# Prologue rework: layer-norm statistics and normalisation moved to the Vector engine, low-part subtraction and zero fills interleaved on GpSimd, third query block's projection deferred into block 0

A Trainium2 kernel in raw Bass, reviewed for correctness before it was run.

## The reference

~~~python
import numpy as np
import jax
import jax.numpy as jnp
def _softmax(x, axis=-1):
    return jax.nn.softmax(x, axis=axis)
def _gelu(x):
    return jax.nn.gelu(x, approximate=True)
def _silu(x):
    return jax.nn.silu(x)
def _sigmoid(x):
    return jax.nn.sigmoid(x)
def _layernorm(x, axis=-1, eps=1e-05):
    m = jnp.mean(x, axis=axis, keepdims=True)
    v = jnp.var(x, axis=axis, keepdims=True)
    return (x - m) / jnp.sqrt(v + eps)
def _scatter_add(tgt, idx, src, axis=0):
    return tgt.at[idx].add(src)
def _segment_sum(src, seg, n):
    return jax.ops.segment_sum(src, seg, n)
kernel_name = 'mk_prb_d1_jaxref_r8_5d4ddb'
def setup_inputs(seed: int=0):
    np.random.seed(seed)
    _w = jnp.asarray
    def _L0_attn_setup():
        import jax, jax.numpy as jnp
        import numpy as np
        B, S, D = (2, 256, 128)
        H, DH = (16, 64)
        SCALE = DH ** (-0.5)
        key = jax.random.key(seed)
        ks = jax.random.split(key, 5)
        def w(k, shape):
            return jax.random.normal(k, shape, dtype=jnp.float32) * 0.02
        return {'x': jax.random.normal(ks[0], (B, S, D), dtype=jnp.float32), 'Wq': w(ks[1], (D, H * DH)), 'Wk': w(ks[2], (D, H * DH)), 'Wv': w(ks[3], (D, H * DH)), 'Wo': w(ks[4], (H * DH, D)), 'bo': jnp.zeros((D,), dtype=jnp.float32)}
    _L0_attn_in = _L0_attn_setup()
    def _L0_ffn_setup():
        import jax, jax.numpy as jnp
        import numpy as np
        B, T, D, E = (4, 128, 128, 8)
        HD = 4 * D
        key = jax.random.key(seed)
        k1, k2, k3, k4 = jax.random.split(key, 4)
        std = 0.5 * D ** (-0.5)
        bound = 3.0 ** 0.5 * std
        x = jax.random.normal(k1, (B, T, D), dtype=jnp.float32)
        router_w = jax.random.normal(k2, (E, D), dtype=jnp.float32) * 0.02
        expert_fc = jax.random.uniform(k3, (E, D, HD), dtype=jnp.float32, minval=-bound, maxval=bound)
        expert_proj = jax.random.normal(k4, (E, D, HD), dtype=jnp.float32) * 0.02
        return {'x': x, 'router_w': router_w, 'expert_fc': expert_fc, 'expert_proj': expert_proj}
    _L0_ffn_in = _L0_ffn_setup()
    _d = {'L0_attn_x': _L0_attn_in['x'], 'L0_attn_Wq': _L0_attn_in['Wq'], 'L0_attn_Wk': _L0_attn_in['Wk'], 'L0_attn_Wv': _L0_attn_in['Wv'], 'L0_attn_Wo': _L0_attn_in['Wo'], 'L0_attn_bo': _L0_attn_in['bo'], 'L0_ffn_router_w': _L0_ffn_in['router_w'], 'L0_ffn_expert_fc': _L0_ffn_in['expert_fc'], 'L0_ffn_expert_proj': _L0_ffn_in['expert_proj']}
    _x0 = _d['L0_attn_x']
    _d['L0_attn_x'] = jax.random.normal(jax.random.fold_in(jax.random.key(seed), 1), (1, 2048, 128), dtype=_x0.dtype)
    del _x0
    return _d
def reference(L0_attn_x, L0_attn_Wq, L0_attn_Wk, L0_attn_Wv, L0_attn_Wo, L0_attn_bo, L0_ffn_router_w, L0_ffn_expert_fc, L0_ffn_expert_proj):
    def _L0_attn_ref(x, Wq, Wk, Wv, Wo, bo):
        import jax, jax.numpy as jnp
        import numpy as np
        B, S, D = (2, 256, 128)
        H, DH = (16, 64)
        SCALE = DH ** (-0.5)
        b, s, _ = x.shape
        q = (x @ Wq).reshape(b, s, H, DH)
        k = (x @ Wk).reshape(b, s, H, DH)
        v = (x @ Wv).reshape(b, s, H, DH)
        scores = jnp.einsum('bqhd,bkhd->bhqk', q, k) * SCALE
        attn = jax.nn.softmax(scores, axis=-1)
        out = jnp.einsum('bhqk,bkhd->bqhd', attn, v).reshape(b, s, H * DH)
        return out @ Wo + bo
    def _L0_ffn_ref(x, router_w, expert_fc, expert_proj):
        import jax, jax.numpy as jnp
        import numpy as np
        B, T, D, E = (4, 128, 128, 8)
        HD = 4 * D
        logits = jnp.einsum('btd,ed->bte', x, router_w)
        probs = jax.nn.softmax(logits, axis=-1)
        expert_ids = jnp.argmax(probs, axis=-1)
        mask = jax.nn.one_hot(expert_ids, E, dtype=x.dtype)
        h = jnp.einsum('btd,edh->ebth', x, expert_fc)
        h = jnp.square(jax.nn.relu(h))
        out_e = jnp.einsum('ebth,edh->ebtd', h, expert_proj)
        output = jnp.einsum('ebtd,bte->btd', out_e, mask)
        return output
    x = L0_attn_x
    xn = _layernorm(x, axis=-1)
    x = x + _L0_attn_ref(xn, L0_attn_Wq, L0_attn_Wk, L0_attn_Wv, L0_attn_Wo, L0_attn_bo) + _L0_ffn_ref(xn, L0_ffn_router_w, L0_ffn_expert_fc, L0_ffn_expert_proj)
    return x
_drawn_inputs = setup_inputs
def setup_inputs(seed=0):
    import zlib
    import numpy as np
    out = dict(_drawn_inputs(seed))
    spreads = {'L0_attn_bo': (0.0, 0.316)}
    factors = {'L0_attn_Wq': 8.0, 'L0_attn_Wk': 8.0, 'L0_attn_Wv': 8.0, 'L0_attn_Wo': 8.0}
    for name, (base, spread) in spreads.items():
        noise = np.random.default_rng([zlib.crc32(name.encode()), seed]).standard_normal(out[name].shape)
        drawn = base * np.exp(spread * noise) if base else spread * noise
        out[name] = jnp.asarray(drawn.astype(out[name].dtype))
    for name, factor in factors.items():
        out[name] = (out[name] * factor).astype(out[name].dtype)
    return out
~~~

## The kernel before

This version passed the check below.

Parts that the change does not touch are left out, as marked.

~~~python
from contextlib import ExitStack
import numpy as np
import concourse.bass as bass
from concourse import mybir
F32 = mybir.dt.float32
F32R = mybir.dt.float32r
U32 = mybir.dt.uint32
I32 = mybir.dt.int32
ALU = mybir.AluOpType
ACT = mybir.ActivationFunctionType
AX = mybir.AxisListType
S, D, H, DH = 2048, 128, 16, 64
E, HD = 8, 512
P = 128
NT = S // P
QB = 512
JB = S // QB
TB = QB // P
PAIRS = H // 2
NB = PAIRS * JB
NC = HD // P
SCALE = DH ** -0.5
EPS = 1e-5
class Lin:
    def __init__(self, off, coef=0, i=None):
        self.off, self.coef, self.i = off, (coef if i is not None else 0), i
    def __add__(self, k):
# ... lines 28 to 39 left out
    def times(self, a, r=0):
        assert self.i is None or a * self.off + r >= 1
        return self.place(a, r)
def wait(eng, sem, value):
    if isinstance(value, int) and value <= 0:
        return
    eng.wait_ge(sem, value)
def address(eng, value):
    return value if isinstance(value, int) else eng.snap(value)
LEAD = 4
UNITS = 16
RING = 4
AT_DEN, AT_KV, AT_Q, AT_WO, AT_NM, AT_T = 2, (4, 10), 6, 8, 12, 13
AT_TOK, AT_UP, AT_DOWN = 5, 7, 11
LOOP = 8
TURNS = (NB - 1) // LOOP
TILES = LOOP * TURNS
assert TILES >= NT + E - 1
AT_LOGIT, AT_RANK = 2, 5
BACK = (4, 5, 6, 7)
def layer(nc, x, wq, wk, wv, wo, bo, router_wT, fc, projT, out):
    with ExitStack() as ctx:
        def sb(name, shape, dt=F32):
            return ctx.enter_context(nc.sbuf_tensor(name, shape, dt))
        def sem(name):
            return ctx.enter_context(nc.semaphore(name))
        def bank(name, n=1):
            return ctx.enter_context(nc.psum_tensor(name, [P, n * QB], F32))
        Y = sb("Y", [P, NT, D])
# ... lines 69 to 75 left out
        V = [sb(f"V{k}", [P, NT, P]) for k in range(2)]
        qhi, qlo, khi, klo = (sb(n, [P, QB], F32R) for n in ("qhi", "qlo", "khi", "klo"))
        wraw = [sb(f"wraw{k}", [P, 3, P]) for k in range(2)]
        whi = [sb(f"whi{k}", [P, 2, P], F32R) for k in range(2)]
        wlo = [sb(f"wlo{k}", [P, 2, P], F32R) for k in range(2)]
        wo_s = [sb(f"wo{k}", [P, D]) for k in range(2)]
        EX = [[sb(f"ex{h}{k}", [P, QB]) for k in range(RING)] for h in range(2)]
        acc = [[sb(f"acc{h}{k}", [P, QB]) for k in range(2)] for h in range(2)]
        xn = V[1]
        total_x, minus_mean, var, std, rstd, shift = (
            sb(n_, [P, NT]) for n_ in ("total_x", "minus_mean", "var", "std", "rstd", "shift"))
        bob, eps = sb("bob", [P, D]), sb("eps", [P, 1])
        rw = sb("rw", [P, E])
        pick, mask, total, cum, place = (sb(n_, [P, E, NT]) for n_ in ("pick", "mask", "total", "cum", "place"))
        top, slot = sb("top", [P, NT]), sb("slot", [P, NT], U32)
        tiles_of, end, start_ = (sb(n_, [P, E]) for n_ in ("tiles_of", "end", "start"))
        past, owner, owner_i = sb("past", [P, TILES, E]), sb("owner", [P, TILES]), sb("owner_i", [P, TILES], I32)
        before_p, gate = sb("before_p", [P, P]), sb("gate", [P, E, NT])
        falling, tokens_in, tile_no, one_e = (
            sb(n_, [P, k]) for n_, k in (("falling", E), ("tokens_in", NT), ("tile_no", TILES), ("one_e", E)))
        tok, tokT, w1, w2 = sb("tok", [P, D]), sb("tokT", [P, P]), sb("w1", [P, HD]), sb("w2", [P, NC, D])
        up, hid, res = sb("up", [P, NC * P]), sb("hid", [P, NC * P]), sb("res", [P, D])
        sorted_x = nc.dram_tensor("sorted_x", (TILES * P, D), F32, kind="Internal").ap()
        sorted_y = nc.dram_tensor("sorted_y", (TILES * P, D), F32, kind="Internal").ap()
# ... lines 100 to 102 left out
        MB = [bank(f"MB{k}", 2) for k in range(2)]
        SB = [bank(f"SB{h}") for h in range(2)]
        OB, XB = bank("OB"), bank("XB")
        t_s, t_m, t_pv, t_q, t_k, t_v, t_den, t_wo, t_nm = (
            sem(f"t_{n}") for n in ("s", "m", "pv", "q", "k", "v", "den", "wo", "nm"))
        a_e, a_o, a_q, a_k, a_w, a_v, a_nm = (sem(f"a_{n}") for n in ("e", "o", "q", "k", "w", "v", "nm"))
        v_m, v_nm, v_q, v_k, v_w, v_a, v_rd, v_y = (
            sem(f"v_{n}") for n in ("m", "nm", "q", "k", "w", "a", "rd", "y"))
        g_a, g_on, g_c = sem("g_a"), sem("g_on"), sem("g_c")
        d_x, d_c = [sem(f"d_x{j}") for j in range(JB)], sem("d_c")
        v_ln, v_mean, v_rs, v_sh, a_xn, a_sq, a_std, t_x, a_x, v_lo, g_y, g_i = (sem(n_) for n_ in (
            "v_ln", "v_mean", "v_rs", "v_sh", "a_xn", "a_sq", "a_std", "t_x", "a_x", "v_lo", "g_y", "g_i"))
        a_q0 = sem("a_q0")
        d_zero, t_lg, t_rk, v_r, v_mask, v_slot, v_own, d_sort = (
            sem(n_) for n_ in ("d_zero", "t_lg", "t_rk", "v_r", "v_mask", "v_slot", "v_own", "d_sort"))
        d_tile, t_tok, t_up, t_down, a_tok, a_up, a_res, g_hid, d_res, d_back, v_back = (
            sem(n_) for n_ in ("d_tile", "t_tok", "t_up", "t_down", "a_tok", "a_up", "a_res", "g_hid", "d_res", "d_back", "v_back"))
        d_q, d_nm = ([sem(f"d_{n}{k}") for k in range(JB)] for n in ("q", "nm"))
        d_k, d_w, d_wo = ([sem(f"d_{n}{k}") for k in range(2)] for n in ("k", "w", "wo"))
        d_k0 = [sem(f"d_k0{c}") for c in range(JB)]
        d_out = sem("d_out")
        QD, KD = 6 * 16, 6 * 16
        def unit(n, kt):
            g = UNITS + kt + LEAD
            return n + g // UNITS, g % UNITS
        def added(n, kt):
            return n.times(NT - 1, max(kt, 1))
        def kv_jobs(n):
            j = n % JB
            return [("k" if j < 2 else "v", n // JB + 1, 2 * (j % 2) + c) for c in range(2)]
        def schedule(eng, first, block, last):
            first()
            block(Lin(0))
            with eng.Fori(0, TURNS) as i:
                for b in range(1, LOOP + 1):
                    block(Lin(b, LOOP, i))
            for n in range(1 + LOOP * TURNS, NB):
                block(Lin(n))
            last()
        def before(n, limit):
            return n.i is not None or n.off < limit
        def q_ready(eng, m):
            wait(eng, d_q[m % JB], (m // JB).times(QD, QD))
        BETWEEN = {1: ("v", 0), 3: ("v", 1), 5: ("v", 2), 7: ("v", 3), 9: ("q", 1), 12: ("q", 2)}
        START = [SB[0], SB[1], OB, XB]
        TX = [MB[j % 2][:, j // 2 * QB:(j // 2 + 1) * QB] for j in range(JB)]
        ORDER = list(range(0, UNITS, 2)) + list(range(1, UNITS, 2))
        def k_ready(eng, pair):
            wait(eng, d_k[pair % 2], (pair // 2).times(JB * KD, JB * KD))
        def chunk(a, j):
            return a[:, j * TB:(j + 1) * TB, :]
        def over(a, n):
            return a.unsqueeze(2).to_broadcast([P, a.shape[1], n])
        def under(a, n):
            return a.unsqueeze(1).to_broadcast([P, n, a.shape[1]])
        def has_tile(n):
            return n.i is not None or 0 < n.off <= TILES
        with nc.Block() as block:
            @block.sync
            def _(sp):
# ... lines 163 to 167 left out
                def load_wo(pair):
                    rows = bass.ds(address(sp, pair.place(P)), P)
                    if pair.i is not None or pair.off:
                        wait(sp, t_wo, pair.times(JB, 1 - JB))
                    sp.dma_start(wo_s[pair % 2][:, :], wo[rows, :]).then_inc(d_wo[pair % 2], 16)
                def copy(dst, src, s):
                    sp.dma_start(dst.bitcast(F32), src.bitcast(F32)).then_inc(s, 16)
                def spread_q(m):
                    k = m % JB
                    wait(sp, v_q, m.times(1, 1))
# ... lines 178 to 199 left out
                def place_max(m):
                    k = m % JB
                    wait(sp, a_nm, m.times(1, 1))
                    wait(sp, g_c, 1)
                    for h in range(2):
                        copy(Q2[k][h][maxrow[h], :], mrow[h * TB:(h + 1) * TB, :], d_nm[k])
                def load_tile(r):
                    e = sp.value_load(owner_i[0:1, bass.ds(r.place(1), 1)], min_val=0, max_val=E - 1)
                    sp.dma_start(tok[:, :], sorted_x[bass.ds(r.place(P), P), :]).then_inc(d_tile, 16)
                    sp.dma_start(w1[:, :], fc[bass.ds(e, 1), :, :].rearrange("e d h -> d (e h)")).then_inc(d_tile, 16)
                    sp.dma_start(w2[:, :, :], projT[bass.ds(e, 1), :, :].rearrange("e (c p) d -> p (e c) d", p=P))\
                      .then_inc(d_tile, 16)
                def store_tile(r):
                    wait(sp, a_res, r.times(1, 1))
                    sp.dma_start(sorted_y[bass.ds(r.place(P), P), :], res[:, :]).then_inc(d_res, 16)
                def first():
                    xv = x.rearrange("o (t p) d -> p (o t) d", p=P)
                    for j in range(JB):
                        sp.dma_start(chunk(Y, j), chunk(xv, j)).then_inc(d_x[j], 16)
                    load_w(Lin(0))
                    sp.dma_start(rw[:, :], router_wT).then_inc(d_c, 16)
                    sp.dma_start(bob[:, :], bo.rearrange("(o d) -> o d", o=1).to_broadcast([P, D])).then_inc(d_c, 16)
                    for c in range(JB):
                        spread_k0(c)
                        if c == 0:
                            spread_q0()
                    load_w(Lin(1))
                    load_wo(Lin(0))
                    sp.wait_ge(g_i, 1)
                    sp.dma_start(sorted_x.rearrange("(r p) d -> p r d", p=P), under(res[:, :], TILES)).then_inc(d_res, 16)
                    for c in range(JB):
                        sp.wait_ge(d_k0[c], 32)
                    sp.wait_ge(v_k, JB)
                    sp.sem_inc(d_k[0], JB * KD)
                    for m in (1, 2):
                        spread_q(Lin(m))
                    place_max(Lin(0))
                def one(n):
                    pair = n // JB
                    if has_tile(n):
                        sp.wait_ge(d_sort, 16 * NT)
                        sp.wait_ge(v_own, 1)
                        load_tile(n - 1)
                    if n % JB == 1:
                        if before(n, NB - 2 * JB):
                            load_w(pair + 2)
                        if before(n, NB - JB):
                            load_wo(pair + 1)
                    spread = kv_jobs(n) if before(n, NB - JB) and n % JB < 2 else [None, None]
                    if spread[0]:
                        spread_k(*spread[0][1:])
                    if before(n, NB - 3):
                        spread_q(n + 3)
                    if spread[1]:
                        spread_k(*spread[1][1:])
                    if has_tile(n):
                        store_tile(n - 1)
                    if before(n, NB - 1):
                        place_max(n + 1)
                def last():
                    ov = out.rearrange("o (t p) d -> p (o t) d", p=P)
                    for j in range(JB):
                        sp.wait_ge(v_y, NB - JB + j + 1)
                        sp.dma_start(ov[:, j * TB:(j + 1) * TB, :], Y[:, j * TB:(j + 1) * TB, :]).then_inc(d_out, 16)
                    sp.wait_ge(d_out, 16 * JB)
                schedule(sp, first, one, last)
            @block.gpsimd
            def _(pool):
                def add(n, kt):
                    a = acc[1][n % 2]
                    wait(pool, a_e, n.times(2 * NT, 2 * kt + 2))
                    if kt == 1:
                        src = EX[1][0]
                    else:
                        wait(pool, g_a, n.times(NT - 1, kt - 1))
                        src = a
                    pool.tensor_tensor(a[:, :], src[:, :], EX[1][kt % RING][:, :], ALU.add).then_inc(g_a, 1)
                def normalise(n):
                    wait(pool, v_rd, n.times(1, 1))
                    wait(pool, a_o, n.times(1, 1))
                    pool.tensor_tensor(on[:, :], osb[:, :], rd[:, :], ALU.mult).then_inc(g_on, 1)
                def square(r):
                    wait(pool, a_up, r.times(1, 1))
                    pool.tensor_tensor(hid[:, :], up[:, :], up[:, :], ALU.mult).then_inc(g_hid, 1)
                def indexed(k):
                    return bass.IndirectOffsetOnAxis(ap=slot[:, k:k + 1], axis=0)
                def sort_tokens(ks):
                    pool.wait_ge(v_slot, 1)
                    pool.wait_ge(d_res, 16)
                    for k in ks:
                        pool.indirect_dma_start(sorted_x, indexed(k), xn[:, k, :], None).then_inc(d_sort, 16)
                def fetch_results(ks):
                    pool.wait_ge(d_res, 16 * (TILES + 1))
                    pool.wait_ge(t_pv, NT * (NB - JB))
                    for k in ks:
                        pool.indirect_dma_start(V[0][:, k, :], None, sorted_y, indexed(k)).then_inc(d_back, 16)
                def first():
                    pool.memset(res[:, :], 0.0).then_inc(g_i, 1)
                    pool.memset(eps[:, :], EPS).then_inc(g_i, 1)
                    pool.memset(ident[:, :], 0.0).then_inc(g_i, 1)
                    pool.wait_ge(g_i, 3)
                    pool.affine_select(out=ident[:, :], in_=ident[:, :], compare_op=ALU.not_equal, fill=1.0,
                                       base=0, pattern=[[-1, P]], channel_multiplier=1).then_inc(g_i, 1)
                    pool.memset(ones[:, :], 1.0).then_inc(g_i, 1)
                    pool.wait_ge(g_i, 5)
                    pool.affine_select(out=before_p[:, :], in_=ones[:, :], compare_op=ALU.is_gt, fill=0.0,
                                       base=0, pattern=[[1, P]], channel_multiplier=-1)
                    pool.memset(one_e[:, :], 1.0)
                    pool.memset(gate[:, :, 1:NT], 1.0)
                    pool.memset(gate[:, :, 0:1], 0.0)
                    for a, n, step, base in ((falling, E, -1, E), (tokens_in, NT, P, 0), (tile_no, TILES, 1, 0)):
                        ins = pool.iota(a[:, :], [[step, n]], base=base, channel_multiplier=0,
                                        allow_small_or_imprecise_dtypes=True)
                    ins.then_inc(g_i, 1)
                    pool.wait_ge(g_i, 6)
                    ins = []
                    for h in range(2):
                        for k in range(2):
                            pool.memset(K2[k][h][other[h], :].bitcast(F32), 0.0)
                        for k in range(JB):
                            ins.append(pool.memset(Q2[k][h][other[h], :].bitcast(F32), 0.0))
                    ins[-1].then_inc(g_c, 1)
                    pool.wait_ge(g_c, 1)
                    for h in range(2):
                        for k in range(2):
                            ins = pool.memset(K2[k][h][maxrow[h], :].bitcast(F32), 1.0)
                    ins.then_inc(g_c, 1)
                    pool.wait_ge(g_c, 2)
                    pool.wait_ge(d_c, 32)
                    for j in range(JB):
                        pool.wait_ge(a_xn, j + 1)
                        pool.tensor_tensor(chunk(Y, j), chunk(Y, j), under(bob[:, :], TB), ALU.add).then_inc(g_y, 1)
                def one(n):
                    for kt in range(1, NT):
                        add(n, kt)
                        if kt == 5 and not (n.i is None and n.off == 0):
                            normalise(n - 1)
                        if kt == AT_UP + 1 and has_tile(n):
# ... lines 338 to 344 left out
            def _(act):
                def exps(n, kt):
                    for h in range(2):
                        wait(act, t_s, n.times(2 * NT, 2 * kt + h + 1))
                        old = (n, kt - RING) if kt >= RING else (n - 1, kt - RING + NT)
                        if n.i is not None or n.off > 0 or kt >= RING:
                            wait(act, t_pv, old[0].times(NT, old[1] + 1))
                            wait(act, (v_a, g_a)[h], added(*old))
                        act.activation(EX[h][kt % RING][:, :], SB[h][:, :], ACT.Exp).then_inc(a_e, 1)
                def split_w(pair):
                    k = pair % 2
                    wait(act, d_w[k], (pair // 2).times(48, 48))
                    wait(act, t_q, pair.times(JB, -JB))
                    act.activation(whi[k][:, :, :], wraw[k][:, 0:2, :], ACT.Copy).then_inc(a_w, 1)
                def high_q(m, XB=XB):
                    wait(act, t_q, m.times(1, 1))
                    if before(m, 1) and m.i is None:
                        pass
                    else:
                        q_ready(act, m - 1)
                    act.activation(qhi[:, :], XB[:, :], ACT.Copy, scale=SCALE).then_inc(a_q, 1)
                def kv(kind, pair, c, XB=XB):
                    if kind == "k":
# ... lines 368 to 378 left out
                def max_rows(m):
                    wait(act, t_nm, m.times(1, 1))
                    if not (m.i is None and m.off == 0):
                        old = m - 1
                        wait(act, d_nm[old % JB], (old // JB).times(32, 32))
                    act.activation(mrow[:, :], XB[0:UNITS // 2, 0:P], ACT.Copy).then_inc(a_nm, 1)
                def take_o(n):
                    wait(act, t_pv, n.times(NT, NT))
                    act.activation(osb[:, :], OB[:, :], ACT.Copy).then_inc(a_o, 1)
                def root(j):
                    act.wait_ge(v_mean, j + 1)
                    for k in range(j * TB, (j + 1) * TB):
                        ins = act.activation(EX[1][j][:, k % TB * D:(k % TB + 1) * D], Y[:, k, :], ACT.Square,
                                             bias=minus_mean[:, k:k + 1], accum_out=var[:, k:k + 1])
                    ins.then_inc(a_sq, 1)
                    act.wait_ge(a_sq, j + 1)
                    c = slice(j * TB, (j + 1) * TB)
                    act.activation(std[:, c], var[:, c], ACT.Sqrt, bias=eps[:, 0:1], scale=1.0 / D).then_inc(a_std, 1)
                def rows(j):
                    act.wait_ge(v_sh, j + 1)
                    for k in range(j * TB, (j + 1) * TB):
                        ins = act.activation(xn[:, k, :], Y[:, k, :], ACT.Identity, bias=shift[:, k:k + 1],
                                             scale=rstd[:, k:k + 1])
                    ins.then_inc(a_xn, 1)
                def turned(j):
                    q = slice(j * QB, (j + 1) * QB)
                    act.wait_ge(t_x, j + 1)
                    act.activation(xhi[:, q], TX[j], ACT.Copy)
                    act.activation(xT[:, q], TX[j], ACT.Copy).then_inc(a_x, 1)
                def high_k0(c):
                    act.wait_ge(t_k, c + 1)
                    for h in range(2):
                        ins = act.activation(K1[0][h][own[h], c * QB:(c + 1) * QB], START[c][own[h], :], ACT.Copy)
                    ins.then_inc(a_k, 1)
                def high_q0():
                    act.wait_ge(t_q, 1)
                    for h in range(2):
                        ins = act.activation(Q1[0][h][own[h], :], SB[0][own[h], :], ACT.Copy, scale=SCALE)
                    ins.then_inc(a_q, 1)
                    act.wait_ge(a_q, 1)
                    for h in range(2):
                        ins = act.activation(Q2[0][h][own[h], :], Q1[0][h][own[h], :], ACT.Copy)
                    ins.then_inc(a_q0, 1)
                def copy_tokens(r):
                    wait(act, t_tok, r.times(1, 1))
# ... lines 424 to 427 left out
                def take_result(r):
                    wait(act, t_down, r.times(1, 1))
                    wait(act, d_res, r.times(16, 16))
                    act.activation(res[:, :], XB[:, 0:D], ACT.Copy).then_inc(a_res, 1)
                def first():
                    act.wait_ge(g_i, 2)
                    act.activation(std[:, 0:1], eps[:, 0:1], ACT.Sqrt)
                    for s_ in range(JB + 3):
                        if s_ < JB:
                            root(s_)
                        if s_ == 1:
                            split_w(Lin(0))
                        if 1 <= s_ < JB + 1:
                            rows(s_ - 1)
                        if 2 <= s_ < JB + 2:
                            turned(s_ - 2)
                        if s_ >= 3:
                            high_k0(s_ - 3)
                            if s_ == 3:
                                high_q0()
                    for u in range(UNITS):
# ... lines 449 to 455 left out
                def one(n):
                    for kt in range(NT):
                        exps(n, kt)
                        if has_tile(n):
# ... lines 460 to 463 left out
                            if kt == AT_DOWN:
                                take_result(n - 1)
                        if kt == 0 and not (n.i is None and n.off == 0):
                            take_o(n - 1)
                        if kt == 1 and n % JB == 0 and before(n, NB - JB):
                            split_w(n // JB + 1)
                        if kt in AT_KV and before(n, NB - JB):
                            kv(*kv_jobs(n)[AT_KV.index(kt)])
                        if kt == AT_Q and before(n, NB - 3):
                            high_q(n + 3)
                        if kt == AT_T and before(n, NB - 1):
                            max_rows(n + 1)
                schedule(act, first, one, lambda: take_o(Lin(NB - 1)))
            @block.vector
            def _(dve):
                def maxima(m, i, u=None):
                    u = i if u is None else u
                    wait(dve, t_m, m.times(UNITS, i + 1))
                    dve.tensor_reduce(mx[:, m % 2, u:u + 1], MB[i % 2][:, :], AX.X, ALU.max).then_inc(v_m, 1)
                def minus_max(m):
                    wait(dve, v_m, m.times(UNITS, UNITS))
                    wait(dve, t_nm, m.times(1, -1))
                    dve.tensor_reduce(nm[:, m % 2, :], mx[:, m % 2, :].rearrange("p (a b) -> p a b", b=2), AX.X,
                                      ALU.max, negate=True).then_inc(v_nm, 1)
                def add(n, kt):
                    a = acc[0][n % 2]
                    wait(dve, a_e, n.times(2 * NT, 2 * kt + 1))
                    if kt == 1:
                        src = EX[0][0]
                    else:
                        wait(dve, v_a, n.times(NT - 1, kt - 1))
                        src = a
                    dve.tensor_tensor(a[:, :], src[:, :], EX[0][kt % RING][:, :], ALU.add).then_inc(v_a, 1)
                def low_w(pair):
                    k = pair % 2
                    wait(dve, a_w, pair.times(1, 1))
                    dve.tensor_tensor(wlo[k][:, :, :], wraw[k][:, 0:2, :], whi[k][:, :, :], ALU.subtract).then_inc(v_w, 1)
                def means(j):
                    c = slice(j * TB, (j + 1) * TB)
                    dve.wait_ge(d_x[j], 16)
                    dve.tensor_reduce(total_x[:, c], chunk(Y, j), AX.X, ALU.add).then_inc(v_ln, 1)
                    dve.wait_ge(v_ln, j + 1)
                    dve.tensor_scalar(minus_mean[:, c], total_x[:, c], -1.0 / D, None, ALU.mult).then_inc(v_mean, 1)
                def scales(j):
                    c = slice(j * TB, (j + 1) * TB)
                    dve.wait_ge(a_std, j + 1)
                    dve.reciprocal(rstd[:, c], std[:, c]).then_inc(v_rs, 1)
                    dve.wait_ge(v_rs, j + 1)
                    dve.tensor_tensor(shift[:, c], minus_mean[:, c], rstd[:, c], ALU.mult).then_inc(v_sh, 1)
                def low_x(j):
                    q = slice(j * QB, (j + 1) * QB)
                    dve.wait_ge(a_x, j + 1)
                    dve.tensor_tensor(xlo[:, q], xT[:, q], xhi[:, q], ALU.subtract).then_inc(v_lo, 1)
                def low_k0(c):
                    q = slice(c * QB, (c + 1) * QB)
                    dve.wait_ge(a_k, c + 1)
                    for h in range(2):
                        ins = dve.tensor_tensor(K2[0][h][own[h], q], START[c][own[h], :], K1[0][h][own[h], q], ALU.subtract)
                    ins.then_inc(v_k, 1)
                def low_q0():
                    dve.wait_ge(a_q, 1)
                    for h in range(2):
                        ins = dve.scalar_tensor_tensor(out=qlo[own[h], :], in0=SB[0][own[h], :], scalar=SCALE,
                                                       in1=Q1[0][h][own[h], :], op0=ALU.mult, op1=ALU.subtract)
                    ins.then_inc(v_q, 1)
                routed = [0]
                def step(ins):
                    routed[0] += 1
                    ins.then_inc(v_r, 1)
                    dve.wait_ge(v_r, routed[0])
                def choose():
                    logit = XB[:, 0:NT * E].rearrange("p (t e) -> p e t", e=E)
                    by_tile = logit.rearrange("p e t -> p t e")
                    dve.wait_ge(t_lg, 1)
                    dve.wait_ge(g_i, 6)
                    step(dve.tensor_reduce(top[:, :], by_tile, AX.X, ALU.max))
                    step(dve.tensor_tensor(pick[:, :, :], logit, under(top[:, :], E), ALU.is_equal))
                    step(dve.tensor_tensor(pick[:, :, :], pick[:, :, :], over(falling[:, :], NT), ALU.mult))
                    step(dve.tensor_reduce(top[:, :], pick[:, :, :].rearrange("p e t -> p t e"), AX.X, ALU.max))
                    dve.tensor_tensor(mask[:, :, :], pick[:, :, :], under(top[:, :], E), ALU.is_equal).then_inc(v_mask, 1)
                def rank():
                    earlier = XB[:, 0:NT * E].rearrange("p (e t) -> p e t", e=E)
# ... lines 546 to 566 left out
                def take_back(j):
                    dve.wait_ge(d_back, 16 * NT)
                    dve.wait_ge(v_y, NB - JB)
                    dve.tensor_tensor(chunk(Y, j), chunk(Y, j), chunk(V[0], j), ALU.add).then_inc(v_back, 1)
                def low_q(m, XB=XB):
                    wait(dve, a_q, m.times(1, 1))
                    dve.scalar_tensor_tensor(out=qlo[:, :], in0=XB[:, :], scalar=SCALE, in1=qhi[:, :],
                                             op0=ALU.mult, op1=ALU.subtract).then_inc(v_q, 1)
                def low_k(pair, c, XB=XB):
                    wait(dve, a_k, pair.times(JB, c + 1))
                    dve.tensor_tensor(klo[:, :], XB[:, :], khi[:, :], ALU.subtract).then_inc(v_k, 1)
                def invert(n):
                    wait(dve, t_den, n.times(1, 1))
                    dve.reciprocal(rd[:, :], XB[:, :]).then_inc(v_rd, 1)
                def sum_up(n):
                    wait(dve, t_wo, n.times(1, 1))
                    if n.i is None and n.off == NB - JB:
                        dve.wait_ge(v_back, JB)
                    y = Y[:, (n % JB) * TB:(n % JB + 1) * TB, :].rearrange("p t d -> p (t d)")
                    dve.tensor_tensor(y, XB[:, :], y, ALU.add).then_inc(v_y, 1)
                def first():
                    means(0)
                    means(1)
                    for s_ in range(1, JB + 3):
                        if s_ < JB + 1:
                            scales(s_ - 1)
                        if s_ < JB - 1:
                            means(s_ + 1)
                        if s_ == 1:
                            low_w(Lin(0))
                        if 2 <= s_ < JB + 2:
                            low_x(s_ - 2)
                        if s_ >= 3:
                            low_k0(s_ - 3)
                        if s_ == 3:
                            low_q0()
                    for u in range(UNITS):
                        maxima(Lin(0), u, ORDER[u])
                        if u in BETWEEN and BETWEEN[u][0] == "q":
                            low_q(Lin(BETWEEN[u][1]))
                    minus_max(Lin(0))
                    for u in range(LEAD - 1):
                        maxima(Lin(1), u)
                def one(n):
                    start = n.i is None and n.off == 0
                    for kt in range(NT):
# ... lines 613 to 627 left out
                        if start and kt == AT_LOGIT:
                            choose()
                        if start and kt == AT_RANK:
                            rank()
                        if n.i is None and n.off == NB - JB + 1 and kt in BACK:
                            take_back(BACK.index(kt))
                        if kt == AT_Q and before(n, NB - 3):
                            low_q(n + 3)
                        if kt == AT_WO:
                            if start:
                                dve.wait_ge(g_y, JB)
                            else:
                                sum_up(n - 1)
                        if kt == AT_NM and before(n, NB - 1):
                            minus_max(n + 1)
                def last():
# ... lines 644 to 648 left out
            def _(pe):
                freed = [None]
                def take_spare(sem_, value):
                    if freed[0]:
                        wait(pe, *freed[0])
                    freed[0] = (sem_, value)
                def turn_x(j):
                    pe.wait_ge(a_xn, j + 1)
                    for k in range(TB):
                        mm = pe.transpose(TX[j][:, k * P:(k + 1) * P], xn[:, j * TB + k, :], ident[:, :])
                    mm.then_inc(t_x, 1)
                def logits():
                    take_spare(v_mask, 1)
                    pe.wait_ge(d_c, 32)
# ... lines 663 to 665 left out
                def ranks():
                    take_spare(v_mask, 2)
                    pe.wait_ge(g_i, 6)
                    pe.wait_ge(v_mask, 1)
                    chosen = mask[:, :, :].rearrange("p e t -> p (e t)")
# ... lines 671 to 688 left out
                def scores(n, kt):
                    par, k, keys = (n // JB) % 2, n % JB, slice(kt * P, (kt + 1) * P)
                    for h in range(2):
                        wait(pe, a_e, n.times(2 * NT, 2 * kt + h - 1))
                        if kt == 0:
                            q_ready(pe, n)
                        pe.matmul(SB[h][:, :], K1[par][h][:, keys], Q1[k][h][:, :], start=True, stop=False)
                        if kt == 0 and h == 0:
                            wait(pe, d_nm[k], (n // JB).times(32, 32))
                            wait(pe, g_c, 2)
                        pe.matmul(SB[h][:, :], K2[par][h][:, keys], Q2[k][h][:, :], start=False, stop=True).then_inc(t_s, 1)
                def max_unit(m, i, u=None):
                    u = i if u is None else u
                    h, q, half = u // 8, u % 8 // 2, u % 2
                    par, k = (m // JB) % 2, m % JB
                    wait(pe, v_m, m.times(UNITS, i - 1))
# ... lines 705 to 722 left out
                def split_product(w, par, c, XB):
# ... lines 724 to 726 left out
                    return pe.matmul(XB[:, :], whi[par][:, w, :], xlo[:, q], start=False, stop=True)
                def make_q(m, bank=XB):
                    if bank is XB:
                        take_spare(v_q, m.times(1, 1))
# ... lines 731 to 766 left out
                def first():
                    pe.wait_ge(g_i, 4)
                    for j in range(JB + 1):
                        if j < JB:
                            turn_x(j)
                        if j:
                            pe.wait_ge(v_lo, j)
                            make_kv("k", Lin(0), j - 1, START[j - 1])
                        if j == 2:
                            pe.wait_ge(v_k, 1)
                            make_q(Lin(0), SB[0])
                    pe.wait_ge(a_x, JB)
                    for u in range(UNITS):
                        if u in (0, UNITS // 2):
# ... lines 781 to 792 left out
                def one(n):
# ... lines 794 to 796 left out
                    for kt in range(NT):
# ... lines 798 to 807 left out
                        if has_tile(n):
                            if kt == AT_TOK:
                                turn_tokens(n - 1)
                            if kt == AT_UP:
                                expert_up(n - 1)
                            if kt == AT_DOWN:
                                expert_down(n - 1)
                        if kt in AT_KV and before(n, NB - JB):
                            make_kv(*kv_jobs(n)[AT_KV.index(kt)])
                        if kt == AT_Q and before(n, NB - 3):
                            make_q(n + 3)
                        if kt == AT_WO and not start:
                            project(n - 1)
                        if kt == AT_T and before(n, NB - 1):
                            turn_max(n + 1)
                        if n.i is None and n.off == NB - 1 and kt:
                            times_v(n, kt - 1)
                        elif kt % 2 == 0:
# ... lines 826 to 837 left out
def kernel(L0_attn_x, L0_attn_Wq, L0_attn_Wk, L0_attn_Wv, L0_attn_Wo, L0_attn_bo, L0_ffn_router_w, L0_ffn_expert_fc,
# ... lines 839 to 848 left out
    aps = [nc.dram_tensor(n, a.shape, mybir.dt.from_np(a.dtype), kind="ExternalInput").ap() for n, a in ins.items()]
    out = nc.dram_tensor("out", (1, S, D), F32, kind="ExternalOutput").ap()
# ... lines 851 to 854 left out
~~~

## The change

The change shortens the prologue before the first attention block. Layer-norm statistics now come from `bn_stats`/`bn_aggr` on the Vector engine, which also writes the normalised rows in one two-op `tensor_scalar`; ScalarE keeps only the square root. The subtraction that forms `xlo` moves to GpSimd, placed between the zero fills of `K2` and `Q2`. Query block 2 is projected in block 0 at `AT_Q`, with block 3 in the `AT_WO` slot that block 0 leaves empty, and the zeroing of `sorted_x` is queued later.

~~~diff
--- before.py
+++ after.py
@@ -81,10 +81,10 @@
         wo_s = [sb(f"wo{k}", [P, D]) for k in range(2)]
         EX = [[sb(f"ex{h}{k}", [P, QB]) for k in range(RING)] for h in range(2)]
         acc = [[sb(f"acc{h}{k}", [P, QB]) for k in range(2)] for h in range(2)]
         xn = V[1]
-        total_x, minus_mean, var, std, rstd, shift = (
-            sb(n_, [P, NT]) for n_ in ("total_x", "minus_mean", "var", "std", "rstd", "shift"))
+        halves, mean_var = sb("halves", [P, NT, 6]), sb("mean_var", [P, NT, 2])
+        std, rstd = sb("std", [P, NT]), sb("rstd", [P, NT])
         bob, eps = sb("bob", [P, D]), sb("eps", [P, 1])
         rw = sb("rw", [P, E])
         pick, mask, total, cum, place = (sb(n_, [P, E, NT]) for n_ in ("pick", "mask", "total", "cum", "place"))
         top, slot = sb("top", [P, NT]), sb("slot", [P, NT], U32)
@@ -109,10 +109,10 @@
         v_m, v_nm, v_q, v_k, v_w, v_a, v_rd, v_y = (
             sem(f"v_{n}") for n in ("m", "nm", "q", "k", "w", "a", "rd", "y"))
         g_a, g_on, g_c = sem("g_a"), sem("g_on"), sem("g_c")
         d_x, d_c = [sem(f"d_x{j}") for j in range(JB)], sem("d_c")
-        v_ln, v_mean, v_rs, v_sh, a_xn, a_sq, a_std, t_x, a_x, v_lo, g_y, g_i = (sem(n_) for n_ in (
-            "v_ln", "v_mean", "v_rs", "v_sh", "a_xn", "a_sq", "a_std", "t_x", "a_x", "v_lo", "g_y", "g_i"))
+        v_half, v_mv, a_std, v_rs, v_xn, t_x, a_x, g_lo, g_y, g_i, g_z = (sem(n_) for n_ in (
+            "v_half", "v_mv", "a_std", "v_rs", "v_xn", "t_x", "a_x", "g_lo", "g_y", "g_i", "g_z"))
         a_q0 = sem("a_q0")
         d_zero, t_lg, t_rk, v_r, v_mask, v_slot, v_own, d_sort = (
             sem(n_) for n_ in ("d_zero", "t_lg", "t_rk", "v_r", "v_mask", "v_slot", "v_own", "d_sort"))
         d_tile, t_tok, t_up, t_down, a_tok, a_up, a_res, g_hid, d_res, d_back, v_back = (
@@ -129,8 +129,12 @@
             return n.times(NT - 1, max(kt, 1))
         def kv_jobs(n):
             j = n % JB
             return [("k" if j < 2 else "v", n // JB + 1, 2 * (j % 2) + c) for c in range(2)]
+        def q_jobs(n, kt):
+            if n.i is None and n.off == 0:
+                return [Lin(2)] * (kt == AT_Q) + [Lin(3)] * (kt == AT_WO)
+            return [n + 3] * (kt == AT_Q and before(n, NB - 3))
         def schedule(eng, first, block, last):
             first()
             block(Lin(0))
             with eng.Fori(0, TURNS) as i:
@@ -142,9 +146,9 @@
         def before(n, limit):
             return n.i is not None or n.off < limit
         def q_ready(eng, m):
             wait(eng, d_q[m % JB], (m // JB).times(QD, QD))
-        BETWEEN = {1: ("v", 0), 3: ("v", 1), 5: ("v", 2), 7: ("v", 3), 9: ("q", 1), 12: ("q", 2)}
+        BETWEEN = {1: ("v", 0), 3: ("v", 1), 5: ("v", 2), 7: ("v", 3), 9: ("q", 1)}
         START = [SB[0], SB[1], OB, XB]
         TX = [MB[j % 2][:, j // 2 * QB:(j // 2 + 1) * QB] for j in range(JB)]
         ORDER = list(range(0, UNITS, 2)) + list(range(1, UNITS, 2))
         def k_ready(eng, pair):
@@ -224,16 +228,15 @@
                         if c == 0:
                             spread_q0()
                     load_w(Lin(1))
                     load_wo(Lin(0))
-                    sp.wait_ge(g_i, 1)
-                    sp.dma_start(sorted_x.rearrange("(r p) d -> p r d", p=P), under(res[:, :], TILES)).then_inc(d_res, 16)
                     for c in range(JB):
                         sp.wait_ge(d_k0[c], 32)
                     sp.wait_ge(v_k, JB)
                     sp.sem_inc(d_k[0], JB * KD)
-                    for m in (1, 2):
-                        spread_q(Lin(m))
+                    spread_q(Lin(1))
+                    sp.wait_ge(g_i, 1)
+                    sp.dma_start(sorted_x.rearrange("(r p) d -> p r d", p=P), under(res[:, :], TILES)).then_inc(d_res, 16)
                     place_max(Lin(0))
                 def one(n):
                     pair = n // JB
                     if has_tile(n):
@@ -247,10 +250,11 @@
                             load_wo(pair + 1)
                     spread = kv_jobs(n) if before(n, NB - JB) and n % JB < 2 else [None, None]
                     if spread[0]:
                         spread_k(*spread[0][1:])
-                    if before(n, NB - 3):
-                        spread_q(n + 3)
+                    for kt in range(NT):
+                        for m in q_jobs(n, kt):
+                            spread_q(m)
                     if spread[1]:
                         spread_k(*spread[1][1:])
                     if has_tile(n):
                         store_tile(n - 1)
@@ -282,8 +286,12 @@
                     wait(pool, a_up, r.times(1, 1))
                     pool.tensor_tensor(hid[:, :], up[:, :], up[:, :], ALU.mult).then_inc(g_hid, 1)
                 def indexed(k):
                     return bass.IndirectOffsetOnAxis(ap=slot[:, k:k + 1], axis=0)
+                def low_x(j):
+                    q = slice(j * QB, (j + 1) * QB)
+                    pool.wait_ge(a_x, j + 1)
+                    pool.tensor_tensor(xlo[:, q], xT[:, q], xhi[:, q], ALU.subtract).then_inc(g_lo, 1)
                 def sort_tokens(ks):
                     pool.wait_ge(v_slot, 1)
                     pool.wait_ge(d_res, 16)
                     for k in ks:
@@ -311,24 +319,26 @@
                         ins = pool.iota(a[:, :], [[step, n]], base=base, channel_multiplier=0,
                                         allow_small_or_imprecise_dtypes=True)
                     ins.then_inc(g_i, 1)
                     pool.wait_ge(g_i, 6)
-                    ins = []
-                    for h in range(2):
-                        for k in range(2):
-                            pool.memset(K2[k][h][other[h], :].bitcast(F32), 0.0)
-                        for k in range(JB):
-                            ins.append(pool.memset(Q2[k][h][other[h], :].bitcast(F32), 0.0))
-                    ins[-1].then_inc(g_c, 1)
-                    pool.wait_ge(g_c, 1)
+                    zeros = [K2[0][h][other[h], :] for h in range(2)]
+                    zeros += [Q2[k][h][other[h], :] for k in range(JB) for h in range(2)]
+                    zeros += [K2[1][h][other[h], :] for h in range(2)]
+                    for k, z in enumerate(zeros):
+                        pool.memset(z.bitcast(F32), 0.0).then_inc(g_z, 1)
+                        if k in (3, 5, 7, 9):
+                            pool.wait_ge(g_z, k + 1)
+                            low_x((k - 3) // 2)
+                            pool.wait_ge(g_lo, (k - 1) // 2)
+                    pool.wait_ge(g_z, len(zeros))
                     for h in range(2):
                         for k in range(2):
                             ins = pool.memset(K2[k][h][maxrow[h], :].bitcast(F32), 1.0)
                     ins.then_inc(g_c, 1)
-                    pool.wait_ge(g_c, 2)
+                    pool.wait_ge(g_c, 1)
                     pool.wait_ge(d_c, 32)
                     for j in range(JB):
-                        pool.wait_ge(a_xn, j + 1)
+                        pool.wait_ge(v_xn, j + 1)
                         pool.tensor_tensor(chunk(Y, j), chunk(Y, j), under(bob[:, :], TB), ALU.add).then_inc(g_y, 1)
                 def one(n):
                     for kt in range(1, NT):
                         add(n, kt)
@@ -385,22 +395,12 @@
                 def take_o(n):
                     wait(act, t_pv, n.times(NT, NT))
                     act.activation(osb[:, :], OB[:, :], ACT.Copy).then_inc(a_o, 1)
                 def root(j):
-                    act.wait_ge(v_mean, j + 1)
-                    for k in range(j * TB, (j + 1) * TB):
-                        ins = act.activation(EX[1][j][:, k % TB * D:(k % TB + 1) * D], Y[:, k, :], ACT.Square,
-                                             bias=minus_mean[:, k:k + 1], accum_out=var[:, k:k + 1])
-                    ins.then_inc(a_sq, 1)
-                    act.wait_ge(a_sq, j + 1)
                     c = slice(j * TB, (j + 1) * TB)
-                    act.activation(std[:, c], var[:, c], ACT.Sqrt, bias=eps[:, 0:1], scale=1.0 / D).then_inc(a_std, 1)
-                def rows(j):
-                    act.wait_ge(v_sh, j + 1)
-                    for k in range(j * TB, (j + 1) * TB):
-                        ins = act.activation(xn[:, k, :], Y[:, k, :], ACT.Identity, bias=shift[:, k:k + 1],
-                                             scale=rstd[:, k:k + 1])
-                    ins.then_inc(a_xn, 1)
+                    act.wait_ge(v_mv, j + 1)
+                    act.activation(std[:, c], mean_var[:, c, 1:2].rearrange("p t o -> p (t o)"), ACT.Sqrt,
+                                   bias=eps[:, 0:1]).then_inc(a_std, 1)
                 def turned(j):
                     q = slice(j * QB, (j + 1) * QB)
                     act.wait_ge(t_x, j + 1)
                     act.activation(xhi[:, q], TX[j], ACT.Copy)
@@ -436,10 +436,8 @@
                         if s_ < JB:
                             root(s_)
                         if s_ == 1:
                             split_w(Lin(0))
-                        if 1 <= s_ < JB + 1:
-                            rows(s_ - 1)
                         if 2 <= s_ < JB + 2:
                             turned(s_ - 2)
                         if s_ >= 3:
                             high_k0(s_ - 3)
@@ -468,10 +466,10 @@
                         if kt == 1 and n % JB == 0 and before(n, NB - JB):
                             split_w(n // JB + 1)
                         if kt in AT_KV and before(n, NB - JB):
                             kv(*kv_jobs(n)[AT_KV.index(kt)])
-                        if kt == AT_Q and before(n, NB - 3):
-                            high_q(n + 3)
+                        for m in q_jobs(n, kt):
+                            high_q(m)
                         if kt == AT_T and before(n, NB - 1):
                             max_rows(n + 1)
                 schedule(act, first, one, lambda: take_o(Lin(NB - 1)))
             @block.vector
@@ -497,24 +495,27 @@
                 def low_w(pair):
                     k = pair % 2
                     wait(dve, a_w, pair.times(1, 1))
                     dve.tensor_tensor(wlo[k][:, :, :], wraw[k][:, 0:2, :], whi[k][:, :, :], ALU.subtract).then_inc(v_w, 1)
-                def means(j):
-                    c = slice(j * TB, (j + 1) * TB)
+                def statistics(j):
+                    tiles = range(j * TB, (j + 1) * TB)
                     dve.wait_ge(d_x[j], 16)
-                    dve.tensor_reduce(total_x[:, c], chunk(Y, j), AX.X, ALU.add).then_inc(v_ln, 1)
-                    dve.wait_ge(v_ln, j + 1)
-                    dve.tensor_scalar(minus_mean[:, c], total_x[:, c], -1.0 / D, None, ALU.mult).then_inc(v_mean, 1)
-                def scales(j):
+                    for k in tiles:
+                        ins = dve.bn_stats(halves[:, k, :], Y[:, k, :])
+                    ins.then_inc(v_half, 1)
+                    dve.wait_ge(v_half, j + 1)
+                    for k in tiles:
+                        ins = dve.bn_aggr(mean_var[:, k, :], halves[:, k, :])
+                    ins.then_inc(v_mv, 1)
+                def rows(j):
                     c = slice(j * TB, (j + 1) * TB)
                     dve.wait_ge(a_std, j + 1)
                     dve.reciprocal(rstd[:, c], std[:, c]).then_inc(v_rs, 1)
                     dve.wait_ge(v_rs, j + 1)
-                    dve.tensor_tensor(shift[:, c], minus_mean[:, c], rstd[:, c], ALU.mult).then_inc(v_sh, 1)
-                def low_x(j):
-                    q = slice(j * QB, (j + 1) * QB)
-                    dve.wait_ge(a_x, j + 1)
-                    dve.tensor_tensor(xlo[:, q], xT[:, q], xhi[:, q], ALU.subtract).then_inc(v_lo, 1)
+                    for k in range(j * TB, (j + 1) * TB):
+                        ins = dve.tensor_scalar(xn[:, k, :], Y[:, k, :], mean_var[:, k, 0:1], rstd[:, k:k + 1],
+                                                ALU.subtract, ALU.mult)
+                    ins.then_inc(v_xn, 1)
                 def low_k0(c):
                     q = slice(c * QB, (c + 1) * QB)
                     dve.wait_ge(a_k, c + 1)
                     for h in range(2):
@@ -584,19 +585,17 @@
                         dve.wait_ge(v_back, JB)
                     y = Y[:, (n % JB) * TB:(n % JB + 1) * TB, :].rearrange("p t d -> p (t d)")
                     dve.tensor_tensor(y, XB[:, :], y, ALU.add).then_inc(v_y, 1)
                 def first():
-                    means(0)
-                    means(1)
+                    statistics(0)
+                    statistics(1)
                     for s_ in range(1, JB + 3):
                         if s_ < JB + 1:
-                            scales(s_ - 1)
+                            rows(s_ - 1)
                         if s_ < JB - 1:
-                            means(s_ + 1)
+                            statistics(s_ + 1)
                         if s_ == 1:
                             low_w(Lin(0))
-                        if 2 <= s_ < JB + 2:
-                            low_x(s_ - 2)
                         if s_ >= 3:
                             low_k0(s_ - 3)
                         if s_ == 3:
                             low_q0()
@@ -630,10 +629,10 @@
                         if start and kt == AT_RANK:
                             rank()
                         if n.i is None and n.off == NB - JB + 1 and kt in BACK:
                             take_back(BACK.index(kt))
-                        if kt == AT_Q and before(n, NB - 3):
-                            low_q(n + 3)
+                        for m in q_jobs(n, kt):
+                            low_q(m)
                         if kt == AT_WO:
                             if start:
                                 dve.wait_ge(g_y, JB)
                             else:
@@ -652,9 +651,9 @@
                     if freed[0]:
                         wait(pe, *freed[0])
                     freed[0] = (sem_, value)
                 def turn_x(j):
-                    pe.wait_ge(a_xn, j + 1)
+                    pe.wait_ge(v_xn, j + 1)
                     for k in range(TB):
                         mm = pe.transpose(TX[j][:, k * P:(k + 1) * P], xn[:, j * TB + k, :], ident[:, :])
                     mm.then_inc(t_x, 1)
                 def logits():
@@ -694,9 +693,9 @@
                             q_ready(pe, n)
                         pe.matmul(SB[h][:, :], K1[par][h][:, keys], Q1[k][h][:, :], start=True, stop=False)
                         if kt == 0 and h == 0:
                             wait(pe, d_nm[k], (n // JB).times(32, 32))
-                            wait(pe, g_c, 2)
+                            wait(pe, g_c, 1)
                         pe.matmul(SB[h][:, :], K2[par][h][:, keys], Q2[k][h][:, :], start=False, stop=True).then_inc(t_s, 1)
                 def max_unit(m, i, u=None):
                     u = i if u is None else u
                     h, q, half = u // 8, u % 8 // 2, u % 2
@@ -769,9 +768,9 @@
                     for j in range(JB + 1):
                         if j < JB:
                             turn_x(j)
                         if j:
-                            pe.wait_ge(v_lo, j)
+                            pe.wait_ge(g_lo, j)
                             make_kv("k", Lin(0), j - 1, START[j - 1])
                         if j == 2:
                             pe.wait_ge(v_k, 1)
                             make_q(Lin(0), SB[0])
@@ -813,10 +812,10 @@
                             if kt == AT_DOWN:
                                 expert_down(n - 1)
                         if kt in AT_KV and before(n, NB - JB):
                             make_kv(*kv_jobs(n)[AT_KV.index(kt)])
-                        if kt == AT_Q and before(n, NB - 3):
-                            make_q(n + 3)
+                        for m in q_jobs(n, kt):
+                            make_q(m)
                         if kt == AT_WO and not start:
                             project(n - 1)
                         if kt == AT_T and before(n, NB - 1):
                             turn_max(n + 1)
~~~

## The check

The check is the build for the chip, then a run in the instruction-level simulator with its race detector on. The run must end, and the outputs must be finite and agree with the reference within bounds. The ways it can end:

A. it passes
B. a data race: two accesses to the same memory (SBUF, PSUM or DRAM) that nothing orders, a PSUM bank conflict among them
C. a semaphore race: a wait that different increments can meet, or an increment or clear that is not ordered with a wait and can change what the wait sees
D. deadlock or hang: instructions wait on each other for ever, whether the build finds the cycle, the simulator stops, or the run times out
E. NaN or inf turns up in an output or on the way
F. wrong values: finite, but they differ from the reference by more than the check allows
G. a read of memory that was never written or still holds another tile's data, or an access out of bounds
H. the build refuses the kernel: no space, an operand or instruction that the hardware rules do not allow, or a check of the builder such as low-precision accumulation
I. the chip stops the program with an error

## The review, before the run

**Layer norm.** `statistics(j)` waits `d_x[j]`, and four `bn_stats` write disjoint six-word rows of `halves`. The last increments `v_half`, and the engine waits for `j + 1` before `bn_aggr` reads. `root(j)` waits `v_mv >= j + 1`. `rows(j)` waits `a_std >= j + 1`, which also covers its own `mean_var` writes, and `v_rs` covers `rstd`. Incrementing only on the last of a same-engine group is the pattern `low_k0` already uses. The aggregate is a population variance, as in `jnp.var`, so dropping `scale=1.0 / D` is right. `(Y - mean) * rstd` matches the reference.

**`Y` and `xn`.** GpSimd adds `bob` into `Y` after `v_xn >= j + 1`, so all Vector reads are finished. PE transposes wait on the same semaphore. ScalarE's later writes to `V[1]`, which is `xn`, follow the chain `v_xn`, `t_x`, ScalarE.

**`xlo`.** `low_x(j)` waits `a_x >= j + 1`, and PE waits `g_lo >= j`. The positions k = 3, 5, 7, 9 give j = 0..3 and self-waits `g_lo` 1..4.

**Cycle check in the prologue.**
- `make_kv` for chunk 0 needs `g_lo` 1, then `a_x` 1, `t_x` 1, `v_xn` 1: Vector's step 1.
- `make_q(Lin(0), SB[0])` needs `v_k` 1, which needs Vector's step 3. Before that step's `low_k0(0)` come only `rows(2)` and earlier work, and `root(2)` depends on `statistics(2)` in step 1.
- PE's `turn_x(2)` needs `rows(2)`, which precedes `low_k0(0)`. `turn_x(3)` comes after `make_q`, and `rows(3)` after `low_q0`. No cycle.
- GpSimd waits on ScalarE here. From GpSimd, ScalarE's prologue waits only for `g_i` 2, and PE's for `g_i` 4, both issued earlier, and for `g_lo` 1 to 4; each `g_lo` needs the `a_x` of the same number, and ScalarE's `turned(j)` comes before its `high_k0(j)`.

**Zero fills.** There are 2 + 8 + 2 = 12 memsets, each incrementing `g_z`. The waits are 4, 6, 8, 10, then 12 before the ones are written to `maxrow`. `g_c` now has one increment, after everything. Both visible consumers, `place_max` and `scores`, wait for 1. `K2[1]` is zeroed last but is still behind that gate.

**Query blocks.** The order stays 0, 1, 2, 3, then `n + 3`.
- Block 0, kt 6: `make_q(2)` follows `ranks`, whose release is `v_mask` 2. `high_q(2)` waits for `d_q[1] >= 96`, and `low_q(2)` waits `a_q >= 3`.
- Block 0, kt 8: `make_q(3)` waits `v_q >= 3`, and `high_q(3)` waits `d_q[2] >= 96`. SP issues `spread_q(2)` after `spread_k(1, 0)`, which needs only kt 4 work.
- `project` is skipped in block 0, so `XB` is free at kt 8. kt 10 waits `v_q >= 4`.
- Block 2's maxima start at block 0, kt 13, after both projections.
- `qhi` and `qlo` are protected by `q_ready(act, m - 1)`. `spread_q` runs in the same order, with k chunk 1 after q 3.
- `split_w(2)` still needs `t_q >= 4`, reached in block 0.

**`sorted_x`.** The zeroing still gives `d_res` 16 before `sort_tokens` scatters and before `take_result(0)` overwrites `res`. It is queued before `place_max(0)`, so nothing waits in a circle.

**PSUM.** Bank ownership is unchanged. `pe.wait_ge(a_x, JB)` still protects `TX` before the maxima reuse `MB`.

**Space.** The statistics tensors grow from 384 to 640 bytes per partition. The Trainium skill's SBUF page puts the usable size at about 208 KiB. The visible tensors plus likely sizes for the hidden ones come to about 207 KiB, so this is tight but appears to fit. The semaphore count falls by one.

**Least trusted place.** `mean_var[:, c, 1:2].rearrange("p t o -> p (t o)")` merges a step-2 dimension with a trailing dimension of size one. The existing `"e d h -> d (e h)"` on one expert also merges a size-one dimension whose step does not fit, so this should be accepted. Next is the GpSimd `tensor_tensor` with a float32r operand: the same instruction form ran on the Vector engine, and rounding of `xlo` is second order.

**Numerics.** The statistics are fp32, and the expected shift in logits is about 1e-6, small against a likely smallest routing gap near 5e-5.

Chances: A 86%, B 3%, C 1%, D 3%, E 1%, F 2%, G 1%, H 3%, I 0%.

Forecast: A

## The result

The version failed with a data race.

~~~text
RaceCondition: Single-core race (core 0)
WRITE(std) without proper synchronization with prior op WRITE(std) which is Activation instruction #1, but this WRITE is only synchronized with Activation instructions through #0.
Prior Instruction I-2131 : ACT Activation wait:S[g_i]>=2 out=[dt.float32@std_set:[[16, 128], [1, 1]]] in=[dt.float32@eps_set:[[1, 128], [1, 1]], 0, 1, 0] func=ActivationFunctionType.Sqrt 
Current Instruction I-2133 : ACT Activation wait:S[v_mv]>=1 out=[dt.float32@std_set:[[16, 128], [1, 4]]] in=[dt.float32@mean_var_set+1:[[32, 128], [2, 4]], dt.float32@eps_set:[[1, 128], [1, 1]], 1, 0] func=ActivationFunctionType.Sqrt  update:S[a_std]++1
~~~

## The repair

A later version passed the same check. Against the failing version:

~~~diff
--- before.py
+++ after.py
@@ -425,19 +425,19 @@
                 def rectify(r):
                     wait(act, t_up, r.times(1, 1))
                     act.activation(up[:, :], XB[:, :], ACT.Relu).then_inc(a_up, 1)
                 def take_result(r):
                     wait(act, t_down, r.times(1, 1))
                     wait(act, d_res, r.times(16, 16))
                     act.activation(res[:, :], XB[:, 0:D], ACT.Copy).then_inc(a_res, 1)
                 def first():
                     act.wait_ge(g_i, 2)
-                    act.activation(std[:, 0:1], eps[:, 0:1], ACT.Sqrt)
+                    act.activation(up[:, 0:1], eps[:, 0:1], ACT.Sqrt)
                     for s_ in range(JB + 3):
                         if s_ < JB:
                             root(s_)
                         if s_ == 1:
                             split_w(Lin(0))
                         if 2 <= s_ < JB + 2:
                             turned(s_ - 2)
                         if s_ >= 3:
                             high_k0(s_ - 3)
~~~

## Why

**The fault.** ScalarE writes the first column of `std` twice, and after the change no semaphore orders the two writes.

The first write is the opening activation in ScalarE's `first()`, which the change does not touch:

`act.activation(std[:, 0:1], eps[:, 0:1], ACT.Sqrt)`

It runs after `act.wait_ge(g_i, 2)` and carries no `then_inc`. No visible code reads its result before `root` overwrites it. It looks like a warm-up for the `Sqrt` table, though the code does not say so.

The second write is in the new `root(j)`, which waits for `v_mv >= j + 1` and then writes `std[:, c]`. For j = 0, `c` is columns 0 to 3, so column 0 is shared. The tool prints both: the prior output is `[[16, 128], [1, 1]]` and the current one `[[16, 128], [1, 4]]`, on the same `std_set` with no offset. The wait `S[v_mv]>=1` identifies `root(0)`. The other three calls write columns 4 to 15 and do not overlap the warm-up.

**Why the wait gives no order.** `v_mv` is incremented by the last `bn_aggr` of `statistics(j)`. For j = 0 that chain goes back through `v_half` to `d_x[0]`: Vector work and a DMA, with no ScalarE instruction in it. When `v_mv` reaches 1, it says nothing about whether the warm-up has finished. The tool states this: the write "is only synchronized with Activation instructions through #0", while the prior write is #1.

**Why the earlier version passed.** Its `root(0)` first issued four `Square` activations after the warm-up. The last one incremented `a_sq`, and `act.wait_ge(a_sq, j + 1)` stood before the `Sqrt`. That wait was written for `var`. Because the increment came from a ScalarE instruction later than the warm-up, it also covered the warm-up. The change deleted the squares, `a_sq` and the wait, since `var` was gone, and the protection of `std` went with them.

**The repair.** One line changes: the warm-up now writes `up[:, 0:1]`. `root(0)` is then the only writer of `std` column 0, so the conflict is removed rather than hidden. Semaphores stay as they were, and the `Sqrt` still runs early.

The new target is safe if the first real write of `up` is ordered after the warm-up. `rectify` waits `t_up`, which PE raises in the blocks. PE's prologue already contains `pe.wait_ge(v_k, 1)`. `low_k0(0)` raises `v_k` after waiting `a_k`, which `high_k0(0)` raises on ScalarE later than the warm-up. `rectify` writes all of `up`, and GpSimd's `square` reads it only after `a_up`.

Every other line of the change stayed in the repaired version, which passed. The `bn_stats` path, the moved `low_x`, the `g_z` count, `q_jobs` and the later zeroing of `sorted_x` therefore needed no repair.

**What is not settled.** The failing run shows this one report and no output values. Keeping the target and adding an increment to the warm-up, with a ScalarE wait before `root(0)`, should also order the writes; that was not run.

## On a chip

Nothing shown settles whether the two writes could land in the wrong order on a chip. The Trainium skill's PSUM page calls ScalarE's queue strict FIFO, and the second write also waits for a DMA and Vector work, so harm looks unlikely; the skill's VectorE page does measure stale same-engine read-after-write, but it gives no write-after-write case. If the order did reverse before the reciprocal read `std`, `std` column 0 would hold sqrt(1e-5), about 0.0032, and `rstd` for token tile 0 would be about 316.

## The review in hindsight

The review missed the fault and gave B 3%. The step that went wrong is in its layer-norm paragraph: "`root(j)` waits `v_mv >= j + 1`." It checked that the wait covers what the `Sqrt` reads, then moved on to `rows(j)`. It never listed the writers of `std`, so the warm-up's write went unexamined.

The other writer is printed in the kernel before the change, in ScalarE's `first()`: `act.activation(std[:, 0:1], eps[:, 0:1], ACT.Sqrt)`. The review came within one line of it when it noted that ScalarE's prologue needs `g_i` 2, the wait directly above.

The deleted `act.wait_ge(a_sq, j + 1)` was a further sign. Asking which earlier ScalarE instructions that wait had covered gives the four squares and the warm-up. Asking what in the new code still waits on a ScalarE increment before `root(0)` gives nothing.

The remaining sections, on cycles, `g_z` counts, query blocks and `sorted_x`, fit the passing repair, which kept all of that code. Its least-trusted place, the `rearrange` of `mean_var`, was accepted: the tool prints that operand as `mean_var_set+1` with step 2 and count 4.

## What to carry to other kernels

When a change deletes a same-engine semaphore and its wait, list every earlier instruction on that engine that the wait covered, not only the producer it was written for. For each buffer in a rewritten stage, list all its writers, including warm-up or dummy instructions in code the change leaves alone. Two writes from one engine other than PE to the same bytes still need an order that the checker can follow, and a wait on another engine's semaphore gives none unless that engine's chain leads back to an increment by the first write or by a later compute instruction or drain on the first write's engine. A dummy write is best aimed at a buffer whose first real write is already ordered well after it.
